# A change to a kernel

A Trainium2 kernel in raw Bass. Each change is traced through the code before it is run; then its result is given, and at the end why.

## The inputs

From the reference program:

~~~python
kernel_name = 'mk_macaron_d1_jaxref_r8_12f43a'
~~~

The reference program's inputs, by name, type and shape:

~~~text
L0_attn_x: float32 [8, 1024, 128]
L0_attn_w_q: float32 [128, 128]
L0_attn_w_k: float32 [128, 128]
L0_attn_w_v: float32 [128, 128]
L0_ffn_input_ids: int32 [2, 64]
L0_ffn_gate_w: float32 [16, 128]
L0_ffn_gate_b: float32 [16]
L0_ffn_w13: float32 [16, 128, 128]
L0_ffn_w2: float32 [16, 128, 64]
L0_ffn_w13_s: float32 [128, 128]
L0_ffn_w2_s: float32 [128, 64]
~~~

## The kernel

This version passes the check below. Parts that the changes do not touch are left out, as marked.

~~~python
from contextlib import ExitStack
import numpy as np
import concourse.bass as bass
from concourse import mybir
P = 128
B, M, D = 8, 1024, 128
INTER, NEXP, TOPK = 64, 16, 4
ROUTE_SCALE = 2.5
EPS = 1e-5
TILE = 512
NB = TILE // P
TILES = B * M // TILE
PAIRS = NEXP * INTER // P
UNITS = PAIRS + 1
QB = M // P
SCORE_SCALE = float(1.0 / np.sqrt(np.float32(D)))
MASKED = -3.0e38
SENTINEL, TAKEN = -3.0e38, 3.0e38
TINY = 1.0e-30
ROUTE = 15
PT_CHUNKS = 12
F32 = mybir.dt.float32
F32R = mybir.dt.float32r
ALU = mybir.AluOpType
ACT = mybir.ActivationFunctionType
AX_X = mybir.AxisListType.X
G_BANK, U_BANK, YT_BANK, Y_BANK, T_BANK = (0, 1), (2, 3), 4, (5, 6), 7
PT_BANK, O_BANK, M_BANK = 4, 6, (5, 7)
STEP_ITEMS = [[("xnT", 0), ("xnT", 1)], [("qkv", 0), ("qkv", 1), ("qkv", 2)], [("qkv", 3), ("qkv", 4), ("qkT", 0)],
              [("qkv", 5), ("qkT", 1)], [("qkv", 6), ("qkv", 7), ("probT", 4)],
              [("qkT", 2), ("probT", 5)], [("qkT", 3), ("probT", 6)], [("probT", 7)]]
SLOTS = [item for step in STEP_ITEMS for item in step]
ITEMS = [item for item in SLOTS if item[0] != "probT"]
TAIL_UNIT = 5
TAIL_ITEMS = ITEMS[:UNITS - TAIL_UNIT]
NEXT_ITEMS = ITEMS[UNITS - TAIL_UNIT:]
def m_bank(item, prologue=False):
    return M_BANK[(ITEMS if prologue else SLOTS).index(item) % 2]
def step_items(step):
    items = STEP_ITEMS[step]
    at = items.index(("probT", step)) if step >= NB else 1
    return items[:at], [item for item in items[at:] if item[0] != "probT"]
ROPE_BUFS = 4
LAG = 3
EARLY = 2
COMB_LOADS = 4
def macaron(nc, x, w13T, w2T, wqkvT, gwT, gate_b, ident_d, mask_d, cos_d, sin_d, comb_d, out):
    x_v = x.rearrange("b (n p) d -> p (b n) d", p=P)
    out_v = out.rearrange("b (n p) d -> p (b n) d", p=P)
    with ExitStack() as ctx:
        def sb(name, shape, dt=F32):
            return ctx.enter_context(nc.sbuf_tensor(name, shape, dt))
        def sem(name):
            return ctx.enter_context(nc.semaphore(name))
        bank = ctx.enter_context(nc.psum_tensor("bank", [P, 8, 512], F32))
        X = sb("X", [P, (B + 1) * QB, D])
# ... lines 57 to 99 left out
        qkv_both = sb("qkv_both", [P, 2, QB, 3 * D])
        qkv = [qkv_both[:, p, :, :] for p in range(2)]
        rope_c = [sb(f"rope_c{p}", [P, 2, D]) for p in range(ROPE_BUFS)]
        rope_s = [sb(f"rope_s{p}", [P, 2, D]) for p in range(ROPE_BUFS)]
        rot = [sb(f"rot{p}", [P, 2, D]) for p in range(ROPE_BUFS)]
        qkT = [sb(f"qkT{p}", [P, 2, 2, M], F32R) for p in range(2)]
        qkT_h = [qkT[p][:, 0, :, :] for p in range(2)]
# ... lines 107 to 175 left out
        a_xl_done = sem("a_xl_done")
        qkv_ready = sem("qkv_ready")
        qkv_done = sem("qkv_done")
        rope_c_done = sem("rope_c_done")
        rope_s_done = sem("rope_s_done")
        rot_done = sem("rot_done")
        qkT_ready = sem("qkT_ready")
        qkT_h_done = sem("qkT_h_done")
        qkT_l_done = sem("qkT_l_done")
# ... lines 185 to 192 left out
        early = slice(0, 2 * EARLY), slice(2 * EARLY, 2 * UNITS - 1)
        def wait(eng, s, n):
            if not isinstance(n, int) or n > 0:
                eng.wait_ge(s, n)
        def tile_blocks(T):
            return bass.ds(NB * T, NB)
        def ln_count(T):
            return T + 1 + ln_count.phase
        def ffn_phase(base):
            ln_count.phase = base // TILES
        block = ctx.enter_context(nc.Block())
        @block.sync
        def _(sp):
            def load(dst, src, s):
                sp.dma_start(dst, src).then_inc(s, 16)
# ... lines 208 to 216 left out
            def comb_rows(T, q):
                sp.wait_ge(combT_done, T + 1)
                sp.dma_start(comb_d[q].rearrange("e (n t) -> (e n) t", n=NB), combT[q][:]).then_inc(comb_written, 16)
                sp.wait_ge(comb_written, 16 * (T + 1))
                src = comb_d[q].rearrange("(j a) t -> a j t", a=2)
                n = PAIRS // COMB_LOADS
                for g in range(COMB_LOADS):
                    for a in range(2):
                        sp.dma_start(comb_b[q][a * INTER:(a + 1) * INTER, n * g:n * (g + 1), :],
                                     src[a:a + 1, n * g:n * (g + 1), :].to_broadcast([INTER, n, TILE])
                                     ).then_inc(comb_loaded[g], 16)
            def store(t):
                sp.wait_ge(x_done, TILES + 1 + t)
                sp.dma_start(out_v[:, tile_blocks(t), :], X[:, tile_blocks(t), :]).then_inc(stored, 16)
            def ffn(base, stores):
                comb_rows(base, 0)
                if stores:
                    sp.wait_ge(scores_ready, B * QB)
                else:
                    load(wqkv_f, wqkvT, attn_loaded)
                    load(mask[:], mask_d, attn_loaded)
                    load(cos[:], cos_d, attn_loaded)
                    load(sin[:], sin_d, attn_loaded)
                comb_rows(base + 1, 1)
                with sp.Fori(0, TILES // 2 - 1) as k:
                    for q in range(2):
                        comb_rows(base + 2 * k + 2 + q, q)
                        if stores:
                            store(2 * k + q)
                if stores:
                    store(TILES - 2)
                    store(TILES - 1)
            ffn(0, False)
            sp.wait_ge(scores_ready, (B - 1) * QB)
            ffn(TILES, True)
            sp.wait_ge(stored, 16 * TILES)
        @block.gpsimd
        def _(pool):
            nc.gpsimd.memset(neg_half[:], -0.5).then_inc(consts_set, 1)
            nc.gpsimd.memset(neg_one[:], -1.0).then_inc(consts_set, 1)
            nc.gpsimd.memset(take[:], SENTINEL).then_inc(consts_set, 1)
            nc.gpsimd.memset(biased[:], SENTINEL).then_inc(consts_set, 1)
            nc.gpsimd.memset(comb[:], 0.0).then_inc(consts_set, 1)
            nc.gpsimd.memset(X[:, B * QB:, :], 0.0).then_inc(consts_set, 1)
            pool.wait_ge(consts_set, 2)
            def low_half(lo, f, hi, done):
                nc.gpsimd.tensor_tensor(lo, f, hi.bitcast(F32), ALU.subtract).then_inc(done, 1)
            def ffn_rstd(T):
                pool.wait_ge(var_done, ln_count(T))
                nc.gpsimd.tensor_tensor(neg_mean[:], mv[:, 0:NB, 0], neg_one[:], ALU.mult).then_inc(neg_mean_done, 1)
                nc.gpsimd.tensor_tensor(rstd[:, 0:NB], var_eps[:, 0:NB], neg_half[:, 0:NB],
                                        ALU.pow).then_inc(rstd_done, 1)
                pool.wait_ge(neg_mean_done, ln_count(T))
                pool.wait_ge(rstd_done, ln_count(T))
                nc.gpsimd.tensor_tensor(neg_shift[:], neg_mean[:], rstd[:, 0:NB], ALU.mult).then_inc(neg_shift_done, 1)
            def ffn_tile(T, q, last=False, base=TILES):
                for j in range(UNITS):
                    g, k = (q + j) % 2, j % 3
                    if j == 0:
                        wait(pool, h_lo_done, UNITS * T)
                    elif j == PAIRS:
                        pool.wait_ge(h_lo_done, UNITS * T + j)
                    pool.wait_ge(h_hi_done, UNITS * T + j + 1)
                    if j < PAIRS:
                        low_half(h_l[k][:], h[g], h_h[k][:], h_lo_done)
                    else:
                        low_half(h_h[k][INTER:P, :], h[g][0:INTER, :], h_h[k][0:INTER, :], h_lo_done)
                    if j == 2 and not last:
                        ffn_rstd(T + 2)
                    elif j == 2 and base == 0:
                        pool.wait_ge(xn_done, TILES + 1)
                        attn_rstd(0)
            def ffn(base):
                ffn_phase(base)
                ffn_rstd(base)
                ffn_rstd(base + 1)
                if base == 0:
                    pool.wait_ge(w13_hi[1], 1)
                    low_half(w13_l[:, early[1], :], w13_f[:, early[1], :], w13_h[:, early[1], :], w13_split[1])
                    pool.wait_ge(w2_hi, 1)
                    low_half(w2_l[:], w2_f, w2_h[:], w2_split)
                ffn_tile(base, 0)
                if base == 0:
                    pool.wait_ge(h_lo_done, UNITS)
                    pool.wait_ge(wqkv_hi, 1)
                    low_half(wqkv_l[:], wqkv_f, wqkv_h[:], wqkv_split)
                with pool.Fori(0, TILES // 2 - 1) as k:
                    ffn_tile(base + 2 * k + 1, 1)
                    ffn_tile(base + 2 * k + 2, 0)
                ffn_tile(base + TILES - 1, 1, True, base)
                pool.wait_ge(h_lo_done, UNITS * (base + TILES))
            def attn_rstd(b):
                pool.wait_ge(a_var_done, b + 1)
                nc.gpsimd.tensor_tensor(rstd[:], var_eps[:], neg_half[:], ALU.pow).then_inc(a_rstd_done, 1)
            def rope_sin(b, p, n):
                s = n % ROPE_BUFS
                pool.wait_ge(qkv_done, QB * b + n + 1)
                wait(pool, rot_done, QB * b + n - ROPE_BUFS + 1)
                src = qkv[p][:, n, 0:2 * D].rearrange("p (w i e) -> p w i e", w=2, e=2)[:, :, :, ::-1]
                nc.gpsimd.tensor_tensor(rope_s[s][:].rearrange("p w (i e) -> p w i e", e=2), src,
                                        sin[:, n, :, :].rearrange("p w (i e) -> p w i e", e=2),
                                        ALU.mult).then_inc(rope_s_done, 1)
            def attn_prep(b, p, first=False):
                for n in range(QB):
                    rope_sin(b, p, n)
                    if n == (NB + 1 if first else QB - 1):
                        attn_rstd(b + 1)
            ffn(0)
            pool.wait_ge(attn_loaded, 16 * 4)
            attn_prep(0, 0, True)
            with pool.Fori(0, B // 2 - 1) as k:
                attn_prep(2 * k + 1, 1)
                attn_prep(2 * k + 2, 0)
            attn_prep(B - 1, 1)
            ffn(TILES)
        @block.scalar
        def _(act):
            def copy(dst, src):
                return nc.scalar.activation(dst, src, ACT.Copy)
            def ffn_xn(T, Tx, n):
                if n == 0:
                    act.wait_ge(neg_shift_done, ln_count(T))
                    wait(act, xnT_ready, T)
                ins = nc.scalar.activation(xn[:, n, :], X[:, bass.ds(NB * Tx + n, 1), :].rearrange("p a d -> p (a d)"),
                                           ACT.Identity, bias=neg_shift[:, n:n + 1], scale=rstd[:, n:n + 1])
                if n == NB - 1:
                    ins.then_inc(xn_done, 1)
            def ffn_xh(T, q):
                act.wait_ge(xnT_ready, T + 1)
                copy(xh[q][:], bank[:, T_BANK, :]).then_inc(xh_done, 1)
            def ffn_gsilu(T):
                act.wait_ge(route_step, ROUTE * T + 4)
                nc.scalar.activation(gsilu[:], logit[:], ACT.Silu).then_inc(gsilu_done, 1)
            def ffn_combT(T, q):
                act.wait_ge(combT_ready, T + 1)
                wait(act, comb_written, 16 * (T - 1))
                copy(combT[q][:], bank[0:NEXP * NB, T_BANK, 0:P]).then_inc(combT_done, 1)
            def ffn_silu(T, q, j):
                g = (q + j) % 2
                rows = P if j < PAIRS else INTER
                act.wait_ge(gate_ready, UNITS * T + j + 1)
                if j >= 2:
                    act.wait_ge(weighted_done, PAIRS * T + j - 1)
                elif j == 1:
                    wait(act, h_done, UNITS * T)
                else:
                    wait(act, weighted_done, PAIRS * T)
                nc.scalar.activation(silu[g][0:rows, :], bank[0:rows, G_BANK[g], :], ACT.Silu).then_inc(silu_done, 1)
            def ffn_h_hi(T, q, j):
                rows = P if j < PAIRS else INTER
                act.wait_ge(h_done, UNITS * T + j + 1)
                wait(act, down_done, UNITS * T + j - 2)
                copy(h_h[j % 3][0:rows, :], h[(q + j) % 2][0:rows, :]).then_inc(h_hi_done, 1)
            def ffn_yT(T, q):
                act.wait_ge(down_done, UNITS * (T + 1))
                wait(act, y_ready, T)
                copy(yT, bank[:, Y_BANK[q], :]).then_inc(yT_done, 1)
            def ffn_tile(T, Tx, q, first, last, attn_next=False):
                for j in range(UNITS):
                    if j == 0 and not last:
                        ffn_xh(T + 1, 1 - q)
                    if j == 6 and not last:
                        ffn_combT(T + 1, 1 - q)
                    ffn_silu(T, q, j)
                    if j >= 1:
                        ffn_h_hi(T, q, j - 1)
                    elif not first:
                        ffn_h_hi(T - 1, 1 - q, UNITS - 1)
                    if j == 2 and not last:
                        ffn_gsilu(T + 1)
                    if j == LAG and not first:
                        ffn_yT(T - 1, 1 - q)
                    if j >= UNITS - 1 - NB and j < UNITS - 1 and not last:
                        ffn_xn(T + 2, Tx + 2, j - (UNITS - 1 - NB))
                    if attn_next and TAIL_UNIT < j:
                        attn_item(ITEMS[j - 1 - TAIL_UNIT], 0, 0, True)
            def ffn(base):
                start = base == 0
                if start:
                    ffn_phase(base)
                    act.wait_ge(gate_loaded, 16 * 3)
                    copy(gw_hl[:, 0:NEXP], gw_f[:]).then_inc(gw_hi, 1)
                    act.wait_ge(w13_loaded[0], 16)
                    copy(w13_h[:, early[0], :], w13_f[:, early[0], :]).then_inc(w13_hi[0], 1)
                    for n in range(NB):
                        ffn_xn(base, 0, n)
                    ffn_xh(base, 0)
                    act.wait_ge(w13_loaded[1], 16)
                    copy(w13_h[:, early[1], :], w13_f[:, early[1], :]).then_inc(w13_hi[1], 1)
                    ffn_gsilu(base)
                    for n in range(NB):
                        ffn_xn(base + 1, 1, n)
                    act.wait_ge(w2_loaded, 16)
                    copy(w2_h[:], w2_f).then_inc(w2_hi, 1)
                    ffn_combT(base, 0)
                ffn_tile(base, 0, 0, True, False)
                if start:
                    act.wait_ge(attn_loaded, 16 * 4)
                    copy(wqkv_h[:], wqkv_f).then_inc(wqkv_hi, 1)
                with act.Fori(0, TILES // 2 - 1) as k:
                    ffn_tile(base + 2 * k + 1, 2 * k + 1, 1, False, False)
                    ffn_tile(base + 2 * k + 2, 2 * k + 2, 0, False, False)
                T = base + TILES - 1
                ffn_tile(T, TILES - 1, 1, False, True, start)
                ffn_h_hi(T, 1, UNITS - 1)
                if start:
                    for item in TAIL_ITEMS[-1:] + NEXT_ITEMS[:2]:
                        attn_item(item, 0, 0, True)
                ffn_yT(T, 1)
            def attn_item(item, b, p, prologue=False):
                kind, n = item
                m = m_bank(item, prologue)
                if kind == "xnT":
                    act.wait_ge(a_xnT_ready, 2 * b + n + 1)
                    copy(xh_half[n][:], bank[:, m, :]).then_inc(a_xh_done, 1)
                elif kind == "qkv":
                    act.wait_ge(qkv_ready, QB * b + n + 1)
                    copy(qkv[p][:, n, :], bank[:, m, 0:3 * D]).then_inc(qkv_done, 1)
                else:
                    act.wait_ge(qkT_ready, QB // 2 * b + n + 1)
                    copy(qkT_h[p][:, :, 2 * P * n:2 * P * (n + 1)],
                         bank[:, m, :].rearrange("p (w c) -> p w c", w=2)).then_inc(qkT_h_done, 1)
            def attn_exp(b, p, i):
                s, w = i % 2, (i + 1) * P
                act.wait_ge(negmax_done, QB * b + i + 1)
                if i >= 2:
                    act.wait_ge(probT_ready, PT_CHUNKS * b + chunk_index(i - 2, 1) + 1)
                else:
                    wait(act, probT_ready, PT_CHUNKS * (b - 1) + chunk_index(QB - 2 + i, 1) + 1)
                nc.scalar.activation(prob[s][:, 0:w],
                                     bank[:, 2 * s:2 * s + 2, :].rearrange("p a c -> p (a c)")[:, 0:w],
                                     ACT.Exp, bias=negmax[s][:], scale=-1.0,
                                     accum_out=rowsum[p][:, i:i + 1]).then_inc(exp_done, 1)
            def attn_probT(b, i, c, last):
                s, m = i % 2, chunk_index(i, c)
                blocks = min(4, i + 1 - 4 * c)
                act.wait_ge(probT_ready, PT_CHUNKS * b + m + 1)
                if c == 0 and i >= 2:
                    act.wait_ge(pv_ready, QB * b + i - 1)
                elif c == 0:
                    wait(act, pv_ready, QB * (b - 1) + QB - 1 + i)
                copy(probT[s][:, 4 * c:4 * c + blocks, :].rearrange("p a c -> p (a c)"),
                     bank[:, probT_bank(i, c, last), 0:blocks * P]).then_inc(probT_done, 1)
            def ffn_prep(i):
                T = TILES
# ... lines 462 to 505 left out
        def _(dve):
            def low_half(lo, f, hi, done):
                nc.vector.tensor_tensor(lo, f, hi.bitcast(F32), ALU.subtract).then_inc(done, 1)
            def ln_stats(blocks, first_block, done, at=0):
                for n in range(blocks):
                    ins = nc.vector.bn_stats(stats[:, at + n, :], X[:, bass.ds(first_block + n, 1), :].rearrange("p a d -> p (a d)"))
                ins.then_inc(done, 1)
            def ln_mean_var(blocks, count, mv_sem, var_sem):
                for n in range(blocks):
                    ins = nc.vector.bn_aggr(mv[:, n, :], stats[:, n, :])
                ins.then_inc(mv_sem, 1)
                dve.wait_ge(mv_sem, count)
                nc.vector.tensor_scalar_add(var_eps[:, 0:blocks], mv[:, 0:blocks, 1], EPS).then_inc(var_sem, 1)
            def ln_apply(blocks, first_block, done, at=0):
                for n in range(at, at + blocks):
                    ins = nc.vector.tensor_scalar(xn[:, n, :], X[:, bass.ds(first_block + n - at, 1), :].rearrange("p a d -> p (a d)"),
                                                  mv[:, n, 0:1], rstd[:, n:n + 1], ALU.subtract, ALU.mult)
                ins.then_inc(done, 1)
            def ffn_xl(T, q):
                dve.wait_ge(xh_done, T + 1)
                nc.vector.tensor_tensor(xl[q][:], bank[:, T_BANK, :], xh[q][:].bitcast(F32),
                                        ALU.subtract).then_inc(xl_done, 1)
            def ffn_logit0(T):
                dve.wait_ge(logits_ready, T + 1)
                nc.vector.reduce_sum(logit0[:], bank[:, T_BANK, 0:NB * 2 * NEXP].rearrange("p (n a e) -> p n e a", n=NB, a=2),
                                     AX_X).then_inc(route_step, 1)
            def ffn_clamp(T):
                dve.wait_ge(route_step, ROUTE * T + 1)
                nc.vector.tensor_scalar(near0[:], logit0[:], -TINY, TINY, ALU.max, ALU.min).then_inc(route_step, 1)
            def ffn_near0(T):
                dve.wait_ge(route_step, ROUTE * T + 2)
                nc.vector.tensor_tensor(near0[:], near0[:], logit0[:], ALU.is_equal).then_inc(route_step, 1)
            def ffn_logit(T):
                dve.wait_ge(route_step, ROUTE * T + 3)
                nc.vector.scalar_tensor_tensor(logit[:], near0[:], 2 * TINY, logit0[:], ALU.mult, ALU.add).then_inc(route_step, 1)
            def ffn_recip(T):
                dve.wait_ge(route_step, ROUTE * T + 4)
                nc.vector.reciprocal(rlogit[:], logit[:]).then_inc(route_step, 1)
            def ffn_score(T):
                dve.wait_ge(gsilu_done, T + 1)
                dve.wait_ge(route_step, ROUTE * T + 5)
                nc.vector.tensor_tensor(score[:], gsilu[:], rlogit[:], ALU.mult).then_inc(route_step, 1)
            def ffn_bias(T):
                dve.wait_ge(route_step, ROUTE * T + 6)
                nc.vector.tensor_tensor(biased[:, :, 0:NEXP], score[:],
                                        gb[:].rearrange("p (a e) -> p a e", a=1).to_broadcast([P, NB, NEXP]),
                                        ALU.add).then_inc(route_step, 1)
            def ffn_biased(T):
                dve.wait_ge(route_step, ROUTE * T + 7)
            def ffn_max(T):
                for n in range(NB):
                    ins = nc.vector.max(top8[:, n, :], biased[:, n, 0:NEXP])
                ins.then_inc(route_step, 1)
            def ffn_top(T):
                dve.wait_ge(route_step, ROUTE * T + 8)
                nc.vector.tensor_copy(take[:, :, 0:TOPK], top8[:, :, 0:TOPK]).then_inc(route_step, 1)
            def ffn_take(T):
                dve.wait_ge(route_step, ROUTE * T + 9)
            def ffn_mark(T):
                for n in range(NB):
                    ins = nc.vector.match_replace(marked[:, n, :], take[:, n, :], biased[:, n, :], TAKEN)
                ins.then_inc(route_step, 1)
            def ffn_chosen(T):
                dve.wait_ge(route_step, ROUTE * T + 10)
                nc.vector.tensor_tensor(chosen[:], marked[:, :, 0:NEXP], biased[:, :, 0:NEXP],
                                        ALU.not_equal).then_inc(route_step, 1)
            def ffn_wsel(T):
                dve.wait_ge(route_step, ROUTE * T + 11)
                nc.vector.tensor_tensor(wsel[:], score[:], chosen[:], ALU.mult).then_inc(route_step, 1)
            def ffn_wsum(T):
                dve.wait_ge(route_step, ROUTE * T + 12)
                nc.vector.reduce_sum(wsum[:], wsel[:], AX_X).then_inc(route_step, 1)
            def ffn_rsum(T):
                dve.wait_ge(route_step, ROUTE * T + 13)
                nc.vector.reciprocal(rsum[:], wsum[:]).then_inc(route_step, 1)
            def ffn_comb(T):
                dve.wait_ge(route_step, ROUTE * T + 14)
                wait(dve, combT_ready, T)
                nc.vector.scalar_tensor_tensor(comb[:, 0:NEXP, :].rearrange("p e n -> p n e"), wsel[:], ROUTE_SCALE,
                                               rsum[:].rearrange("p (n e) -> p n e", e=1).to_broadcast([P, NB, NEXP]),
                                               ALU.mult, ALU.mult).then_inc(route_step, 1)
            def ffn_weighted(T, q, j):
                dve.wait_ge(silu_done, UNITS * T + j + 1)
                dve.wait_ge(comb_loaded[j * COMB_LOADS // PAIRS], 32 * (T + 1))
                nc.vector.tensor_tensor(weighted[j % 2], silu[(q + j) % 2], comb_b[q][:, j, :], ALU.mult).then_inc(weighted_done, 1)
            def ffn_h(T, q, j):
                g = (q + j) % 2
                wait(dve, h_lo_done, UNITS * T + j - 1)
                if j < PAIRS:
                    dve.wait_ge(weighted_done, PAIRS * T + j + 1)
                    dve.wait_ge(up_ready, PAIRS * T + j + 1)
                    nc.vector.tensor_tensor(h[g], weighted[j % 2], bank[:, U_BANK[j % 2], :], ALU.mult).then_inc(h_done, 1)
                else:
                    dve.wait_ge(silu_done, UNITS * T + j + 1)
                    nc.vector.tensor_tensor(h[g][0:INTER, :], silu[g][0:INTER, :], bank[INTER:P, G_BANK[g], :],
                                            ALU.mult).then_inc(h_done, 1)
            def ffn_stats(T, Tx, n):
                ins = nc.vector.bn_stats(stats[:, n, :], X[:, bass.ds(NB * Tx + n, 1), :].rearrange("p a d -> p (a d)"))
                if n == NB - 1:
                    ins.then_inc(stats_done, 1)
            def ffn_stats_wait(T):
                dve.wait_ge(stats_done, ln_count(T))
            def ffn_mv(T):
                for n in range(NB):
                    ins = nc.vector.bn_aggr(mv[:, n, :], stats[:, n, :])
                ins.then_inc(mv_done, 1)
            def ffn_var(T):
                dve.wait_ge(mv_done, ln_count(T))
                nc.vector.tensor_scalar_add(var_eps[:, 0:NB], mv[:, 0:NB, 1], EPS).then_inc(var_done, 1)
            def residual(T, Tx):
                dve.wait_ge(y_ready, T + 1)
                xt = X[:, tile_blocks(Tx), :]
                nc.vector.scalar_tensor_tensor(xt, bank[:, YT_BANK, :].rearrange("p (n d) -> p n d", n=NB), 0.5, xt,
                                               ALU.mult, ALU.add).then_inc(x_done, 1)
            def ffn_tile(T, Tx, q, first, last, attn_next=False):
                N, L, Lx = T + 1, T + 2, Tx + 2
# ... lines 622 to 644 left out
                ffn_stats_wait(L)
                ffn_weighted(T, q, 2)
                ffn_mv(L)
                ffn_recip(N)
                ffn_h(T, q, 2)
                ffn_score(N)
                ffn_var(L)
                ffn_bias(N)
                ffn_biased(N)
                ffn_weighted(T, q, 3)
                ffn_max(N)
                ffn_h(T, q, 3)
                ffn_top(N)
                ffn_take(N)
                ffn_weighted(T, q, 4)
                ffn_mark(N)
                ffn_h(T, q, 4)
                ffn_chosen(N)
                ffn_wsel(N)
                ffn_wsum(N)
                ffn_rsum(N)
                ffn_comb(N)
                for j in (5, 6):
                    ffn_weighted(T, q, j)
                    ffn_h(T, q, j)
                ffn_weighted(T, q, 7)
                if not first:
                    residual(T - 1, Tx - 1)
                ffn_h(T, q, 7)
                ffn_h(T, q, 8)
            def ffn_start():
                ffn_phase(0)
                dve.wait_ge(x_loaded[0], 16)
                for n in range(NB):
                    ffn_stats(0, 0, n)
                ffn_stats_wait(0)
                ffn_mv(0)
                ffn_var(0)
                dve.wait_ge(gw_hi, 1)
                low_half(gw_hl[:, NEXP:2 * NEXP], gw_f[:], gw_hl[:, 0:NEXP], gw_split)
                dve.wait_ge(w13_hi[0], 1)
                low_half(w13_l[:, early[0], :], w13_f[:, early[0], :], w13_h[:, early[0], :], w13_split[0])
                ffn_xl(0, 0)
                dve.wait_ge(x_loaded[1], 16)
                for n in range(NB):
                    ffn_stats(1, 1, n)
                ffn_logit0(0)
                ffn_clamp(0)
                ffn_stats_wait(1)
                ffn_near0(0)
                ffn_mv(1)
                ffn_logit(0)
                ffn_var(1)
                ffn_recip(0)
                dve.wait_ge(consts_set, 6)
                ffn_score(0)
                ffn_bias(0)
                ffn_top4(0)
                ffn_weights(0)
            def ffn_top4(T):
                ffn_biased(T)
                ffn_max(T)
                ffn_top(T)
                ffn_take(T)
                ffn_mark(T)
            def ffn_weights(T):
                ffn_chosen(T)
                ffn_wsel(T)
                ffn_wsum(T)
                ffn_rsum(T)
                ffn_comb(T)
            def ffn(base):
                start = base == 0
                if start:
                    ffn_start()
                ffn_tile(base, 0, 0, True, False)
                if start:
                    dve.wait_ge(x_loaded[2], 16)
                with dve.Fori(0, TILES // 2 - 1) as k:
                    ffn_tile(base + 2 * k + 1, 2 * k + 1, 1, False, False)
                    ffn_tile(base + 2 * k + 2, 2 * k + 2, 0, False, False)
                ffn_tile(base + TILES - 1, TILES - 1, 1, False, True, start)
                if start:
                    attn_start_tail()
                residual(base + TILES - 1, TILES - 1)
            def rope_add(b, n):
                s = n % ROPE_BUFS
                dve.wait_ge(rope_c_done, QB * b + n + 1)
                dve.wait_ge(rope_s_done, QB * b + n + 1)
                wait(dve, qkT_ready, QB // 2 * b + (n - ROPE_BUFS) // 2 + 1)
                nc.vector.tensor_tensor(rot[s][:], rope_c[s][:], rope_s[s][:], ALU.add).then_inc(rot_done, 1)
            def attn_item(item, b, p, prologue=False):
                kind, n = item
                m = m_bank(item, prologue)
                if kind == "xnT":
                    dve.wait_ge(a_xh_done, 2 * b + n + 1)
                    nc.vector.tensor_tensor(xl_half[n][:], bank[:, m, :], xh_half[n][:].bitcast(F32),
                                            ALU.subtract).then_inc(a_xl_done, 1)
                elif kind == "qkv":
                    s = n % ROPE_BUFS
                    dve.wait_ge(qkv_done, QB * b + n + 1)
                    nc.vector.tensor_tensor(rope_c[s][:], qkv[p][:, n, 0:2 * D].rearrange("p (w d) -> p w d", w=2),
                                            cos[:, n, :, :], ALU.mult).then_inc(rope_c_done, 1)
                    if n >= 1:
                        rope_add(b, n - 1)
                else:
                    if n == QB // 2 - 2:
                        rope_add(b, QB - 1)
                    dve.wait_ge(qkT_h_done, QB // 2 * b + n + 1)
                    cols = slice(2 * P * n, 2 * P * (n + 1))
                    nc.vector.tensor_tensor(qkT_l[p][:, :, cols], bank[:, m, :].rearrange("p (w c) -> p w c", w=2),
                                            qkT_h[p][:, :, cols].bitcast(F32), ALU.subtract).then_inc(qkT_l_done, 1)
            def attn_max(b, i):
                s, w = i % 2, (i + 1) * P
                row = bank[:, 2 * s:2 * s + 2, :].rearrange("p a c -> p (a c)")[:, 0:w]
                nc.vector.tensor_tensor_reduce(row, row, mask[:, M - i * P:M + P], -1.0, 0.0 - MASKED, ALU.add, ALU.min,
                                               negmax[s][:]).then_inc(negmax_done, 1)
            def attn_rrow(b, p, i):
                dve.wait_ge(exp_done, QB * b + i + 1)
                nc.vector.reciprocal(rrow[p][:, i:i + 1], rowsum[p][:, i:i + 1]).then_inc(rrow_done, 1)
            def attn_residual(b, p, i):
                dve.wait_ge(rrow_done, QB * b + i + 1)
                dve.wait_ge(pv_ready, QB * b + i + 1)
                xb = X[:, bass.ds(QB * b + i, 1), :].rearrange("p a d -> p (a d)")
                nc.vector.scalar_tensor_tensor(xb, bank[:, O_BANK, 0:D], rrow[p][:, i:i + 1], xb,
                                               ALU.mult, ALU.add).then_inc(attn_done, 1)
            def attn_stats(b):
                dve.wait_ge(a_stats_done, 2 * b + 2)
            def attn_ln(b, part):
                if part < 2:
                    ln_stats(NB, QB * b + NB * part, a_stats_done, NB * part)
                elif part == 2:
                    ln_mean_var(QB, b + 1, a_mv_done, a_var_done)
                else:
                    half = part - 3
                    dve.wait_ge(a_rstd_done, b + 1)
                    wait(dve, a_xnT_ready, 2 * (b - 1) + half + 1)
                    ln_apply(NB, QB * b + NB * half, a_xn_done, NB * half)
            def ffn_prep(i):
                T = TILES
                if i == 0:
                    ffn_phase(T)
                    for n in range(NB):
                        ffn_stats(T, 0, n)
                    ffn_stats_wait(T)
                    ffn_mv(T)
                    ffn_var(T)
                elif i == 3:
                    ffn_xl(T, 0)
                    for n in range(NB):
                        ffn_stats(T + 1, 1, n)
                    ffn_stats_wait(T + 1)
                elif i == 4:
                    ffn_logit0(T)
                    ffn_clamp(T)
                    ffn_mv(T + 1)
                    ffn_near0(T)
                    ffn_var(T + 1)
                    ffn_logit(T)
                    ffn_recip(T)
                elif i == 5:
                    ffn_score(T)
                    ffn_bias(T)
                    ffn_top4(T)
                elif i == 6:
                    ffn_weights(T)
            def attn_start(j):
                if j < 2:
                    attn_ln(0, j)
                elif j == 2:
                    attn_stats(0)
                    attn_ln(0, 2)
                elif 3 < j <= TAIL_UNIT:
                    attn_ln(0, j - 1)
                elif j > TAIL_UNIT:
                    attn_item(ITEMS[j - 1 - TAIL_UNIT], 0, 0, True)
            def attn_start_tail():
                dve.wait_ge(attn_loaded, 16 * 4)
                attn_item(TAIL_ITEMS[-2], 0, 0, True)
                attn_ln(1, 0)
                attn_item(TAIL_ITEMS[-1], 0, 0, True)
                attn_item(NEXT_ITEMS[0], 0, 0, True)
                attn_ln(1, 1)
                attn_stats(1)
                attn_item(NEXT_ITEMS[1], 0, 0, True)
            def attn_batch(b, p, first, last):
                for i in range(QB):
                    if i == 5 and not last:
                        attn_stats(b + 2)
                    if i + 1 < QB or not last:
                        dve.wait_ge(scores_ready, QB * b + i + 2)
                    attn_rrow(b, p, i)
                    if i + 1 < QB:
# ... lines 838 to 871 left out
        def _(pe):
            def mm(dst, lhsT, rhs, start, stop):
                return nc.tensor.matmul(dst, lhsT, rhs, start=start, stop=stop)
            def mm3(dst, lh, ll, rh, rl, start=True, stop=True):
                mm(dst, lh, rh, start, False)
                mm(dst, lh, rl, False, False)
                return mm(dst, ll, rh, False, stop)
            def ffn_xnT(T):
                pe.wait_ge(xn_done, ln_count(T))
                wait(pe, combT_done, T)
                for n in range(NB):
                    ins = nc.tensor.transpose(bank[:, T_BANK, n * P:(n + 1) * P], xn[:, n, :], ident[:])
                ins.then_inc(xnT_ready, 1)
            def ffn_logits(T, q):
                pe.wait_ge(xl_done, T + 1)
                for n in range(NB):
                    blk, at = slice(n * P, (n + 1) * P), 2 * NEXP * n
                    mm(bank[:, T_BANK, at:at + 2 * NEXP], xh[q][:, blk], gw_hl[:], True, False)
                    ins = mm(bank[:, T_BANK, at:at + NEXP], xl[q][:, blk], gw_hl[:, 0:NEXP], False, True)
                ins.then_inc(logits_ready, 1)
            def ffn_combT(T):
                pe.wait_ge(route_step, ROUTE * (T + 1))
                nc.tensor.transpose(bank[:, T_BANK, 0:P], comb[:].rearrange("p e n -> p (e n)"),
                                    ident[:]).then_inc(combT_ready, 1)
            def ffn_y(T):
                pe.wait_ge(yT_done, T + 1)
                wait(pe, x_done, T)
                for n in range(NB):
                    ins = nc.tensor.transpose(bank[:, YT_BANK, n * P:(n + 1) * P], yT[:, n * P:(n + 1) * P], ident[:])
                ins.then_inc(y_ready, 1)
            def ffn_up(T, q, j, T_next):
                g, c = (q + j) % 2, j % 2
                if j == 1:
                    wait(pe, h_done, UNITS * T)
                else:
                    wait(pe, silu_done, UNITS * T + j - 1)
                mm3(bank[:, G_BANK[g], :], w13_h[:, 2 * j, :], w13_l[:, 2 * j, :], xh[q][:], xl[q][:]).then_inc(gate_ready, 1)
                if j == 1 and T_next is not None:
                    ffn_logits(T_next, 1 - q)
                if j < PAIRS:
                    if j >= 2:
                        pe.wait_ge(h_done, UNITS * T + j - 1)
                    else:
                        wait(pe, h_done, UNITS * (T - 1) + PAIRS - 1 + j)
                    mm3(bank[:, U_BANK[c], :], w13_h[:, 2 * j + 1, :], w13_l[:, 2 * j + 1, :],
                        xh[q][:], xl[q][:]).then_inc(up_ready, 1)
            def ffn_down(T, q, j):
                pe.wait_ge(h_lo_done, UNITS * T + j + 1)
                if j == 0:
                    wait(pe, yT_done, T - 1)
                Y, k = bank[:, Y_BANK[q], :], j % 3
                if j < PAIRS:
                    mm(Y, w2_h[:, j, :], h_h[k][:], j == 0, False)
                    mm(Y, w2_l[:, j, :], h_h[k][:], False, False)
                    ins = mm(Y, w2_h[:, j, :], h_l[k][:], False, False)
                else:
                    mm(Y, w2_h[:, j, :], h_h[k][:], False, False)
                    ins = mm(Y, w2_l[:, j, :], h_h[k][:], False, True)
                ins.then_inc(down_done, 1)
            def ffn_tile(T, q, first, last, start, attn_next=False):
                if not start and not last:
                    ffn_xnT(T + 1)
                for j in range(UNITS):
                    if start and j == EARLY:
                        pe.wait_ge(w13_split[1], 1)
                        pe.wait_ge(w2_split, 1)
                    ffn_up(T, q, j, None if last else T + 1)
                    if start and j == 0:
                        ffn_combT(T)
                        ffn_xnT(T + 1)
                    if j == 6 and not last:
                        ffn_combT(T + 1)
                    if j >= LAG:
                        ffn_down(T, q, j - LAG)
                    elif not first:
                        ffn_down(T - 1, 1 - q, UNITS - LAG + j)
                    if attn_next and j >= TAIL_UNIT:
                        attn_item(ITEMS[j - TAIL_UNIT], 0, 0, True)
                    if j == 4 and not first:
                        ffn_y(T - 1)
            def ffn(base):
                start = base == 0
                if start:
                    ffn_phase(base)
                    pe.wait_ge(gate_loaded, 16 * 3)
                    ffn_xnT(base)
                    pe.wait_ge(gw_split, 1)
                    ffn_logits(base, 0)
                    pe.wait_ge(w13_split[0], 1)
                ffn_tile(base, 0, True, False, start)
                with pe.Fori(0, TILES // 2 - 1) as k:
                    ffn_tile(base + 2 * k + 1, 1, False, False, False)
                    ffn_tile(base + 2 * k + 2, 0, False, False, False)
                T = base + TILES - 1
                if start:
                    pe.wait_ge(wqkv_split, 1)
                ffn_tile(T, 1, False, True, False, start)
                for j in range(UNITS - LAG, UNITS):
                    ffn_down(T, 1, j)
                    if start:
                        attn_item(NEXT_ITEMS[j - UNITS + LAG], 0, 0, True)
                ffn_y(T)
            def attn_item(item, b, p, prologue=False):
                kind, n = item
                order = ITEMS if prologue else SLOTS
                at, m = order.index(item), m_bank(item, prologue)
                kind2, n2 = order[at - 2]
                row = b if at >= 2 else b - 1
                if prologue and at == 0:
                    pe.wait_ge(yT_done, TILES - 1)
                elif prologue and at == 1:
                    pe.wait_ge(combT_done, TILES)
                elif at < 2 and isinstance(b, int) and b == 1:
                    pe.wait_ge(qkT_l_done, QB // 2)
                elif kind2 == "xnT":
                    pe.wait_ge(a_xl_done, 2 * row + n2 + 1)
                elif kind2 == "qkv":
                    wait(pe, qkv_done, QB * row + n2 + 1)
                elif kind2 == "qkT":
                    wait(pe, qkT_l_done, QB // 2 * row + n2 + 1)
                else:
                    wait(pe, probT_done, PT_CHUNKS * (row - 1) + chunk_index(n2, 1) + 1)
                if kind == "xnT":
                    pe.wait_ge(a_xn_done, 2 * b + n + 1)
                    for a in range(NB):
                        ins = nc.tensor.transpose(bank[:, m, a * P:(a + 1) * P], xn[:, NB * n + a, :], ident[:])
                    ins.then_inc(a_xnT_ready, 1)
                elif kind == "qkv":
                    a, blk = n // NB, slice(n % NB * P, (n % NB + 1) * P)
                    pe.wait_ge(a_xl_done, 2 * b + a + 1)
                    mm3(bank[:, m, 0:3 * D], xh_half[a][:, blk], xl_half[a][:, blk], wqkv_h[:], wqkv_l[:]).then_inc(qkv_ready, 1)
                else:
                    pe.wait_ge(rot_done, QB * b + 2 * n + 2)
                    for a in range(2):
                        for w in range(2):
                            c = w * 2 * P + a * P
                            ins = nc.tensor.transpose(bank[:, m, c:c + P], rot[(2 * n + a) % ROPE_BUFS][:, w, :], ident[:])
                    ins.then_inc(qkT_ready, 1)
            def attn_scores(b, p, i):
                s = i % 2
                pe.wait_ge(qkT_l_done, QB // 2 * b + i // 2 + 1)
                wait(pe, exp_done, QB * b + i - 1)
                qs = slice(i * P, (i + 1) * P)
                for c in range(1 + i // 4):
                    k0, k1 = 512 * c, min(512 * (c + 1), (i + 1) * P)
                    dst = bank[:, 2 * s + c, 0:k1 - k0]
                    ins = mm3(dst, qkT_h[p][:, 0, qs], qkT_l[p][:, 0, qs], qkT_h[p][:, 1, k0:k1], qkT_l[p][:, 1, k0:k1])
                ins.then_inc(scores_ready, 1)
            def attn_probT(b, i, c, last):
                s, m = i % 2, chunk_index(i, c)
                if c == 0:
                    pe.wait_ge(exp_done, QB * b + i + 1)
                if c == 0:
                    wait(pe, probT_done, PT_CHUNKS * (b if i else b - 1) + chunk_index((i - 1) % QB, 0) + 1)
                elif last:
                    if i > NB:
                        pe.wait_ge(probT_done, PT_CHUNKS * b + chunk_index(i - 1, 1) + 1)
                else:
                    kind2, n2 = SLOTS[SLOTS.index(("probT", i)) - 2]
                    if kind2 == "qkv":
                        pe.wait_ge(qkv_done, QB * (b + 1) + n2 + 1)
                    elif kind2 == "qkT":
                        pe.wait_ge(qkT_l_done, QB // 2 * (b + 1) + n2 + 1)
                    else:
                        pe.wait_ge(probT_done, PT_CHUNKS * b + chunk_index(n2, 1) + 1)
                blocks = min(4, i + 1 - 4 * c)
                for a in range(blocks):
                    k0 = (4 * c + a) * P
                    ins = nc.tensor.transpose(bank[:, probT_bank(i, c, last), a * P:(a + 1) * P], prob[s][:, k0:k0 + P], ident[:])
                ins.then_inc(probT_ready, 1)
            def attn_pv(b, p, i):
                s = i % 2
                wait(pe, attn_done, QB * b + i)
                for kb in range(i + 1):
                    if kb % 4 == 0:
                        pe.wait_ge(probT_done, PT_CHUNKS * b + chunk_index(i, kb // 4) + 1)
                    ins = mm(bank[:, O_BANK, 0:D], probT[s][:, kb, :], qkv[p][:, kb, 2 * D:3 * D], kb == 0, kb == i)
                ins.then_inc(pv_ready, 1)
            def ffn_prep(i):
                T = TILES
                if i == 3:
                    ffn_phase(T)
                    pe.wait_ge(qkT_l_done, B * QB // 2)
                    ffn_xnT(T)
                elif i == 4:
                    ffn_logits(T, 0)
                elif i == 7:
                    ffn_combT(T)
            def attn_batch(b, p, first, last):
                for i in range(QB):
                    if i + 1 < QB:
                        attn_scores(b, p, i + 1)
                    elif not last:
                        attn_scores(b + 1, 1 - p, 0)
                    before, after = ([], []) if last else step_items(i)
                    if i == 0:
                        for item in before:
                            attn_item(item, b + 1, 1 - p)
                    if i >= 1:
                        attn_pv(b, p, i - 1)
                    elif not first:
                        attn_pv(b - 1, 1 - p, QB - 1)
                    if last:
                        ffn_prep(i)
                    attn_probT(b, i, 0, last)
                    if i >= 1:
                        for item in before:
                            attn_item(item, b + 1, 1 - p)
                    if i >= NB:
                        attn_probT(b, i, 1, last)
                    for item in after:
                        attn_item(item, b + 1, 1 - p)
            ffn(0)
            for item in NEXT_ITEMS[LAG:]:
                attn_item(item, 0, 0, True)
            pe.wait_ge(x_done, TILES)
            attn_scores(0, 0, 0)
            attn_batch(0, 0, True, False)
            with pe.Fori(0, B // 2 - 1) as k:
                attn_batch(2 * k + 1, 1, False, False)
                attn_batch(2 * k + 2, 0, False, False)
            attn_batch(B - 1, 1, False, True)
            attn_pv(B - 1, 1, QB - 1)
            ffn(TILES)
def probT_bank(i, c, last):
    return PT_BANK if c == 0 else M_BANK[0] if last else m_bank(("probT", i))
def chunk_index(i, c):
    c = min(c, i // 4)
    return i if i < 4 else 4 + 2 * (i - 4) + c
def rope_tables():
    f = np.float32
    i = np.arange(D // 2, dtype=f)
    theta = np.power(f(10000.0), (f(-2.0) * (i - f(1.0)) / f(D)).astype(f)).astype(f)
    ang = (np.arange(M, dtype=f)[:, None] * theta[None, :]).astype(f).astype(np.float64)
    c = np.repeat(np.cos(ang).astype(f), 2, axis=1)
    s = np.repeat(np.sin(ang).astype(f), 2, axis=1)
    s[:, 1::2] *= -1
    scale = np.array([SCORE_SCALE, 1.0])[:, None]
    return [(t.reshape(QB, P, 1, D).astype(np.float64) * scale).astype(f).transpose(1, 0, 2, 3) for t in (c, s)]
def kernel(**inputs):
    import concourse.bacc as bacc
    from concourse.bass_utils import run_bass_kernel_spmd
    a = {k: np.asarray(v) for k, v in inputs.items()}
    w13 = a["L0_ffn_w13"].reshape(PAIRS, 2, 2, INTER, D).transpose(4, 0, 2, 1, 3).reshape(D, 2 * PAIRS, P)
    w13T = np.concatenate([w13, a["L0_ffn_w13_s"].T.reshape(D, 1, P)], axis=1)
    w2 = a["L0_ffn_w2"].reshape(PAIRS, 2, D, INTER).transpose(1, 3, 0, 2).reshape(P, PAIRS, D)
    w2s = np.concatenate([a["L0_ffn_w2_s"].T, a["L0_ffn_w2_s"].T], axis=0)
    w2T = np.concatenate([w2, w2s.reshape(P, 1, D)], axis=1)
    wqkvT = np.concatenate([a["L0_attn_w_q"].T, a["L0_attn_w_k"].T, a["L0_attn_w_v"].T], axis=1)
    row, col = np.arange(P)[:, None], np.arange(P)[None, :]
    mask = np.where(col > row, np.float32(MASKED), np.float32(0.0)).astype(np.float32)
    mask = np.concatenate([np.zeros((P, M), np.float32), mask], axis=1)
    cos, sin = rope_tables()
    arrays = {
        "x": a["L0_attn_x"], "w13T": w13T, "w2T": w2T, "wqkvT": wqkvT, "gwT": a["L0_ffn_gate_w"].T,
        "gate_b": np.tile(a["L0_ffn_gate_b"].reshape(1, NEXP), (P, 1)),
# ... lines 1128 to 1131 left out
    args = [nc.dram_tensor(k, v.shape, mybir.dt.from_np(v.dtype), kind="ExternalInput").ap() for k, v in arrays.items()]
    args.append(nc.dram_tensor("comb_rows", (2, NEXP, TILE), F32, kind="Internal").ap())
    args.append(nc.dram_tensor("out_x", (B, M, D), F32, kind="ExternalOutput").ap())
# ... lines 1135 to 1138 left out
~~~

## The check

Each version is built for the chip and then run in the instruction-level simulator with its race detector on. The run must end, and the outputs must be finite and agree with the reference within bounds. A version can fail by a data race, a semaphore race, a deadlock, NaN or inf, wrong values, a read of memory that it has not written, or a refusal by the build. The simulator fills memory that was never written with NaN and refuses most reads of bytes that still belong to an earlier tile. The race detector takes semaphore waits and drains, with what follows from them, as order. Queue order serves between TensorE's matmuls and transposes, except in the row-tile case below; on another engine it does not order a compute instruction's write after an earlier compute instruction's read, whatever the distance. It also counts as data races, when nothing orders them, two engines on one PSUM bank and 32-partition quadrant, reads included; two matmuls from different row tiles of one tiling mode into one bank and quadrant; and two Pool instructions in which different Q7 cores both read or both write the same 16 partitions, the cores being counted from each operand's start partition. A wait on an engine's compute instruction covers its earlier compute instructions. Most reads of SBUF or PSUM bytes last written under another tensor's name are refused, padding included.

## Change 1, to the kernel above

~~~diff
--- before.py
+++ after.py
@@ -316,9 +316,16 @@
                 nc.gpsimd.tensor_tensor(rope_s[s][:].rearrange("p w (i e) -> p w i e", e=2), src,
                                         sin[:, n, :, :].rearrange("p w (i e) -> p w i e", e=2),
                                         ALU.mult).then_inc(rope_s_done, 1)
+            def rope_add(b, n):
+                s = n % ROPE_BUFS
+                pool.wait_ge(rope_c_done, QB * b + n + 1)
+                pool.wait_ge(rope_s_done, QB * b + n + 1)
+                wait(pool, qkT_ready, QB // 2 * b + (n - ROPE_BUFS) // 2 + 1)
+                nc.gpsimd.tensor_tensor(rot[s][:], rope_c[s][:], rope_s[s][:], ALU.add).then_inc(rot_done, 1)
             def attn_prep(b, p, first=False):
                 for n in range(QB):
                     rope_sin(b, p, n)
+                    rope_add(b, n)
                     if n == (NB + 1 if first else QB - 1):
                         attn_rstd(b + 1)
             ffn(0)
@@ -727,12 +734,6 @@
                 if start:
                     attn_start_tail()
                 residual(base + TILES - 1, TILES - 1)
-            def rope_add(b, n):
-                s = n % ROPE_BUFS
-                dve.wait_ge(rope_c_done, QB * b + n + 1)
-                dve.wait_ge(rope_s_done, QB * b + n + 1)
-                wait(dve, qkT_ready, QB // 2 * b + (n - ROPE_BUFS) // 2 + 1)
-                nc.vector.tensor_tensor(rot[s][:], rope_c[s][:], rope_s[s][:], ALU.add).then_inc(rot_done, 1)
             def attn_item(item, b, p, prologue=False):
                 kind, n = item
                 m = m_bank(item, prologue)
@@ -742,14 +743,11 @@
                                             ALU.subtract).then_inc(a_xl_done, 1)
                 elif kind == "qkv":
                     s = n % ROPE_BUFS
-                    dve.wait_ge(qkv_done, QB * b + n + 1)
-                    nc.vector.tensor_tensor(rope_c[s][:], qkv[p][:, n, 0:2 * D].rearrange("p (w d) -> p w d", w=2),
+                    dve.wait_ge(qkv_ready, QB * b + n + 1)
+                    wait(dve, rot_done, QB * b + n - ROPE_BUFS + 1)
+                    nc.vector.tensor_tensor(rope_c[s][:], bank[:, m, 0:2 * D].rearrange("p (w d) -> p w d", w=2),
                                             cos[:, n, :, :], ALU.mult).then_inc(rope_c_done, 1)
-                    if n >= 1:
-                        rope_add(b, n - 1)
                 else:
-                    if n == QB // 2 - 2:
-                        rope_add(b, QB - 1)
                     dve.wait_ge(qkT_h_done, QB // 2 * b + n + 1)
                     cols = slice(2 * P * n, 2 * P * (n + 1))
                     nc.vector.tensor_tensor(qkT_l[p][:, :, cols], bank[:, m, :].rearrange("p (w c) -> p w c", w=2),
@@ -987,6 +985,7 @@
                     pe.wait_ge(a_xl_done, 2 * row + n2 + 1)
                 elif kind2 == "qkv":
                     wait(pe, qkv_done, QB * row + n2 + 1)
+                    wait(pe, rope_c_done, QB * row + n2 + 1)
                 elif kind2 == "qkT":
                     wait(pe, qkT_l_done, QB // 2 * row + n2 + 1)
                 else:
@@ -1030,6 +1029,7 @@
                     kind2, n2 = SLOTS[SLOTS.index(("probT", i)) - 2]
                     if kind2 == "qkv":
                         pe.wait_ge(qkv_done, QB * (b + 1) + n2 + 1)
+                        pe.wait_ge(rope_c_done, QB * (b + 1) + n2 + 1)
                     elif kind2 == "qkT":
                         pe.wait_ge(qkT_l_done, QB // 2 * (b + 1) + n2 + 1)
                     else:
~~~

### Trace

1. Hunks in order.
 - Hunk 1: `rope_add` appears in the Pool block as `nc.gpsimd.tensor_tensor` on `rot[s]`, `rope_c[s]`, `rope_s[s]`. It waits on `rope_c_done`, `rope_s_done` and `qkT_ready` and increments `rot_done`. `attn_prep` calls it after each `rope_sin`.
 - Hunk 2: the Vector `rope_add` is removed with its three waits.
 - Hunk 3: the Vector "qkv" item waits on `qkv_ready` instead of `qkv_done`, gains `wait(dve, rot_done, QB * b + n - ROPE_BUFS + 1)`, and reads `bank[:, m, 0:2 * D]` instead of `qkv[p]`. Both calls of `rope_add` go.
 - Hunk 4: PE `attn_item` gains a wait on `rope_c_done` where `kind2 == "qkv"`.
 - Hunk 5: PE `attn_probT` gains the same wait for batch b+1.

2. Pool `rope_add`, legality. `rot`, `rope_c` and `rope_s` are `sb(...)` tensors of shape [P, 2, D] in F32, so no operand lies in PSUM, which GpSimd cannot reach. All start at partition 0, so each Q7 core works on its own 16 partitions. `rope_s` is written by the Pool instruction just before. The line `pool.wait_ge(rope_s_done, QB * b + n + 1)` waits for that producer, so the read after write closes.

3. Does `rope_add` read `rope_c[s]` before it exists, or does Vector overwrite it too soon?
 - For n=0, b=0: `rope_c_done` ≥ 1, which only the Vector multiply for n=0 raises.
 - For n=4 (s=0): Vector waits `rot_done` ≥ 4-4+1 = 1, so the add for n=0 has finished reading slot 0.
 - For b=1, n=0: `rot_done` ≥ 8-4+1 = 5, which is the add of (0, 4), the earlier user of slot 0.
 - The new Vector wait closes the reuse of `rope_c`. For `rope_s`, `rope_sin` already holds `wait(pool, rot_done, QB * b + n - ROPE_BUFS + 1)`.

4. Reuse of `rot[s]`. PE transposes `rot` slots 2n and 2n+1 for qkT n.
 - n=4: `qkT_ready` ≥ (4-4)//2+1 = 1, covering slots 0 and 1.
 - n=7: ≥ 3//2+1 = 2, covering slots 2 and 3.
 - b=1, n=0: ≥ 4 + (-4)//2 + 1 = 3, covering blocks 4 and 5.
 - b=0, n=0 to 3: ≤ 0, so the helper skips it.
 The increments are attached to the last transpose, and PE's write order covers the earlier ones. `rot_done` and `rope_s_done` are now each raised by Pool alone, in order, so no count has two sources.

5. Can Pool, Vector and PE now wait in a ring in the prologue? The order is xnT0, xnT1, qkv0 to qkv4, qkT0, qkv5, qkT1, qkv6, qkv7, qkT2, qkT3.
 - PE reaches qkv2 (at=4) after `ffn_down` 6 and waits `rope_c_done` ≥ 1. Vector raises that in `attn_start_tail` with `TAIL_ITEMS[-2]` = qkv0, whose `rot_done` count is -3 and is skipped.
 - PE at qkv4 (at=6) waits `rope_c_done` ≥ 3. Vector raises that at `NEXT_ITEMS[0]` = qkv2, before `residual` waits for `y_ready`.
 - qkT0 waits `rot_done` ≥ 2. Pool supplies it after its `ffn(0)`, and `rope_c` 0 and 1 were already made.
 - Vector's qkv4 needs `rot_done` ≥ 1, which is supplied likewise.
 - Pool's `attn_rstd(1)` now follows the add of n=5, which needs `rope_c_done` ≥ 6 and `qkT_ready` ≥ 1.
 The Vector order between qkv5 and the layer norm of batch 1 is left out, so no ring is shown there and none can be excluded from those lines.

6. The PSUM read in hunk 3: which other engine uses bank m at the same time? For qkv0 in the prologue, `m_bank` gives `ITEMS.index` 2, so M_BANK[0] = bank 5. Scalar runs `act.wait_ge(qkv_ready, QB * b + n + 1)` and then `copy(qkv[p][:, n, :], bank[:, m, 0:3 * D])`, a read of bank 5 over 128 partitions. Vector now runs `dve.wait_ge(qkv_ready, QB * b + n + 1)` and multiplies from `bank[:, m, 0:2 * D]`, the same bank and all four quadrants. Both are released by `qkv_ready` = 1.

7. Does some other wait order those two reads?
 - Vector before Scalar: the copy waits only on `qkv_ready`. Scalar's queue before it holds `ffn_silu` and `ffn_h_hi` of the last tile, and no wait on `rope_c_done`.
 - Scalar before Vector: the removed `qkv_done` wait was that order. For n=0 the `rot_done` count is -3 and skipped. Vector's earlier `ffn_h(T, q, 8)` waits `silu_done` for unit 8, but in Scalar's `ffn_tile` the call `attn_item(ITEMS[2], ...)` at j=8 is issued after that silu, so its count does not cover the copy. `attn_loaded` comes from DMA.
 - A middle trip, (b, 4): `rot_done` ≥ 8b+1 implies `rope_sin` saw `qkv_done` ≥ 8b+1, four blocks behind the copy of block 4.
 - Last block, (b, 7): `rot_done` ≥ 8b+4 implies the copy of block 3 only.
 Nothing orders the pair on any trip. The Trainium skill's PSUM page states that Scalar and Vector reads of one bank and quadrant at once raise a collision, reads against reads included, and the check counts this as a data race.

8. Hunks 4 and 5: do they cover the bank's next write? At slot distance 2, PE waits both `qkv_done` and `rope_c_done` of the earlier item, with QB*row+n2+1 in `attn_item` and QB*(b+1)+n2+1 in `attn_probT`. Both readers are finished before PE overwrites the bank, so the write after read closes. These waits order PE against each reader, never one reader against the other.

9. Weighing. The slot reuse in steps 3 and 4 and the overwrite in step 8 are held by waits. The ring question in step 5 is open only where lines are left out. The pair in step 7 is unordered from the first block, qkv0 on bank 5 in the tail of `ffn(0)`, on every schedule and before the omitted attention batches matter. The forecast is a data race: Scalar's copy and Vector's cosine multiply both reading one PSUM bank.

Verdict before the run: it fails with a data race (chance of passing: 3 in 100).

### Result

The version failed with a data race.

~~~text
PsumBankConflict: PSUM bank conflict (core 0): DVE READ(bank) and the earlier Activation READ(bank) both use PSUM bank 5, partitions 0-31, and nothing orders them: the earlier instruction is Activation instruction #426 and engine DVE is only synchronized with Activation instructions through #424.
Prior Instruction I-1358 : ACT Activation wait:S[qkv_ready]>=1 out=[dt.float32@qkv_both_set:[[6144, 128], [1, 384]]] in=[dt.float32@bank_set+2560:[[4096, 128], [1, 384]], 0, 1, 0] func=ActivationFunctionType.Copy  update:S[qkv_done]++1
Current Instruction I-3072 : DVE TensorTensor wait:S[qkv_ready]>=1 out=[dt.float32@rope_c0_set:[[256, 128], [1, 256]]] in=[dt.float32@bank_set+2560:[[4096, 128], [1, 256]], dt.float32@cos_set:[[2048, 128], [1, 256]]] op=AluOpType.mult  update:S[rope_c_done]++1
~~~

## Trying a fix

Step 7 found this fault: I-1358, Scalar's copy of `qkv` block 0 (Activation #426), and I-3072, Vector's cosine multiply, both wait `qkv_ready` >= 1 and read bank 5. Vector knows Activation only through #424. Vector must wait for the copy's `qkv_done`.

~~~diff
--- before.py
+++ after.py
@@ -744,5 +744,5 @@
                 elif kind == "qkv":
                     s = n % ROPE_BUFS
-                    dve.wait_ge(qkv_ready, QB * b + n + 1)
+                    dve.wait_ge(qkv_done, QB * b + n + 1)
                     wait(dve, rot_done, QB * b + n - ROPE_BUFS + 1)
                     nc.vector.tensor_tensor(rope_c[s][:], bank[:, m, 0:2 * D].rearrange("p (w d) -> p w d", w=2),
~~~

`qkv_done` at 8b+n+1 puts the copy of block n before Vector's read of the same bank, on every trip, and implies `qkv_ready`. PE still waits for both readers. The copy waits on nothing that the multiply raises for that block, so no ring appears in the printed lines. Adds now run on Pool, and the left-out order of Vector's layer norm in `attn_batch` is the remaining risk, likely harmless. Chance of passing: 88 in 100.

The patched version passed the check.

The run confirms that Vector's wait on `qkv_done` cures the fault; the patched version was not run on a chip. It gives up the overlap of copy and multiply, while the PSUM operand and the Pool adds stay. "Vector must wait" is too strong: a wait of the copy for `rope_c_done` would order the same pair, but it was not run, and left-out lines of `attn_batch` would decide whether it makes a ring. "Likely harmless" guessed at left-out lines. Hunks 4 and 5 were not tested alone.

## Why change 1 failed

The rule comes from the stated check and the Trainium skill's PSUM page: two engines in one bank and quadrant need an order, reads included. Before the change Vector waited for `qkv_done` and read `qkv[p]` in SBUF, so the bank had one reader. A chip raises the collision error, and can return wrong data, when the two reads overlap in time; how often they do was not run.

The trace in hindsight. The forecast was right; steps 6 and 7 decided it. Step 7's "Nothing orders the pair on any trip" rests, for the batches inside `attn_batch`, on left-out lines; only the first block is reported. Step 5 left open a ring among Pool, Vector and PE. The patched version keeps the same waits, with `qkv_done` in place of `qkv_ready`, and ended, so that doubt is settled for the simulator. The waits on which steps 2, 3, 4 and 8 rest also stand in the patched version.

To carry over. When an operand moves from an SBUF copy to a PSUM bank that another engine also uses, check that a wait or a drain, directly or through a chain, orders the two engines' accesses, in either order. A wait on the producing matmul alone releases both readers, and read against read in one bank and quadrant is a conflict where nothing orders them.
